# A change to a kernel

A Trainium2 kernel in raw Bass. Each change is traced through the code before it is run; then its result is given, and at the end why.

## The inputs

From the reference program:

~~~python
kernel_name = 'mk_gnn_preln_d2_gnn_r32_00f11a'
~~~

The reference program's inputs, by name, type and shape:

~~~text
x: float32 [3125, 256]
src: int32 [53125]
dst: int32 [53125]
edge_attr_64: float32 [53125, 64]
edge_weight: float32 [53125]
L0_gnn_w1: float32 [64, 256]
L0_gnn_b1: float32 [256]
L0_gnn_w2: float32 [256, 256]
L0_gnn_b2: float32 [256]
L0_gnn_ln_w: float32 [256]
L0_gnn_ln_b: float32 [256]
L0_gnn_wq: float32 [256, 256]
L0_gnn_bq: float32 [256]
L0_gnn_wk: float32 [256, 256]
L0_gnn_bk: float32 [256]
L0_gnn_wv: float32 [256, 256]
L0_gnn_bv: float32 [256]
L0_gnn_wo: float32 [256, 256]
L0_gnn_bo: float32 [256]
L0_gnn_gate: float32 [1]
L1_gnn_W: float32 [256, 256]
L1_gnn_a_l: float32 [1, 4, 64]
L1_gnn_a_r: float32 [1, 4, 64]
~~~

## The kernel

This version passes the check below. Parts that the changes do not touch are left out, as marked.

~~~python
from contextlib import ExitStack
import numpy as np
import concourse.bass as bass
from concourse import mybir
ALU = mybir.AluOpType
ACT = mybir.ActivationFunctionType
AX = mybir.AxisListType
DVE = mybir.EngineType.DVE
PE = mybir.EngineType.PE
ACT_ENGINE = mybir.EngineType.Activation
F32 = mybir.dt.float32
BF16 = mybir.dt.bfloat16
I32 = mybir.dt.int32
P = 128
# ... lines 15 to 21 left out
class Step:
    def __init__(self, k, u, unroll, total):
        self.k, self.u, self.unroll, self.total = k, u, unroll, total
    def back(self, d):
        return Step(self.k, self.u - d, self.unroll, self.total)
    @property
    def n(self):
        return self.k * self.unroll + self.u
    def real(self):
        return not isinstance(self.k, int) or 0 <= self.n < self.total
    def first(self, count):
        return isinstance(self.k, int) and self.n < count
    def slot(self, ring):
# ... lines 35 to 43 stand in the diff
    for k in range(head):
        turn(k, unroll)
    if tail > head:
        with eng.Fori(head, tail) as k:
            turn(k, unroll)
    for k in range(tail, -(-(total + lag) // unroll)):
        turn(k, min(unroll, total + lag - k * unroll))
def gnn_kernel(nc, x, src, dst, edge_attr_64, edge_weight, w1, b1, w2, b2, ln_w, ln_b, wq, bq, wk, bk,
               wv, bv, wo, bo, gate, W, a_l, a_r, out):
    N, H = x.shape
    E, RBF = edge_attr_64.shape
    NH0 = 8
    HD0 = H // NH0
    _, NH1, HD1 = a_l.shape
    HE = HD1 + 1
    NT = -(-N // P)
    NLAST = N - (NT - 1) * P
# ... lines 61 to 68 stand in the diff
    NG = (E + NT * (GE - 1)) // GE
    NG = -(-NG // 4) * 4
    NS = NG * GE
    MINUSED = -(-E // GE)
    REC = H + 4
    KVX = 3 * H
# ... lines 75 to 86 stand in the diff
    with ExitStack() as ctx:
        def sb(name, shape, dt=F32):
            return ctx.enter_context(nc.sbuf_tensor(name, shape, dt))
        def sem(name):
            return ctx.enter_context(nc.semaphore(name))
        iota1 = sb("iota1", [P, P])
        iota_g = sb("iota_g", [P, NG])
        row_no = sb("row_no", [P, 1])
        ident = sb("ident", [P, P])
        ident_b = sb("ident_b", [P, P], BF16)
        upper = sb("upper", [P, P])
        ones = sb("ones", [P, P])
        w1_sb = sb("w1_sb", [P, H])
        w2_sb = sb("w2_sb", [P, 2, H])
        wqkv = sb("wqkv", [P, 2, KVX])
# ... lines 102 to 104 left out
        bqkv = sb("bqkv", [P, KVX])
        b2_bc = sb("b2_bc", [P, H])
        lnw_bc = sb("lnw_bc", [P, H])
        lnb_bc = sb("lnb_bc", [P, H])
        bo_bc = sb("bo_bc", [P, H])
# ... lines 110 to 112 left out
        xs = sb("xs", [P, NT, H])
        hq = sb("hq", [P, NT, H])
        mv = sb("mv", [P, NT, 2])
        rstd = sb("rstd", [P, NT])
        nmr = sb("nmr", [P, NT])
# ... lines 118 to 136 stand in the diff
        meta_s = sb("meta_s", [P, NG, GJ, 2])
        arena_n = 13056
        arena = sb("arena", [P, arena_n])
        at = [0]
        def carve(n):
            v = arena[:, at[0]:at[0] + n]
            at[0] += n
            assert at[0] <= arena_n, at[0]
            return v
        rbf = carve(2 * COLS * RBF).rearrange("p (s c n) -> p s c n", s=2, c=COLS)
# ... lines 147 to 151 left out
        src_i = carve(CC).bitcast(I32)
        dst_i = carve(CC).bitcast(I32)
        cut_in = carve(CC)
        part_i = carve(CC).bitcast(I32)
        pos_f = carve(CC)
# ... lines 157 to 165 stand in the diff
        kvx_low = carve(4 * GJ * KVX).rearrange("p (s c n) -> p s c n", s=4, c=GJ)
        kvx_high = work[:, NT * H:NT * H + 4 * GJ * KVX].rearrange("p (s c n) -> p s c n", s=4, c=GJ)
        assert 4 * GJ * KVX <= NT * NH1 * HE
# ... lines 169 to 171 left out
        at[0] = 0
# ... lines 173 to 181 left out
        at[0] = 0
# ... lines 183 to 207 left out
        seen = sb("seen", [P, NH1, ME, ME])
# ... lines 209 to 220 left out
        selcol = sb("selcol", [P, NH1])
        sel = sb("sel", [P, NH1, P], BF16)
# ... lines 223 to 228 stand in the diff
                S[name] = sem(name)
            return S[name]
        block = ctx.enter_context(nc.Block())
        def alone(eng):
            eng.sem_inc(s("waited_" + ("pool" if eng is nc.gpsimd else "dve")), 1)
        def tiles_of(eng, k, lag, count=8):
# ... lines 235 to 245 left out
        def rows_base(r):
            return 32 * (NG // 8) if r < 8 else 16 * 4 * (QUADS // 8)
        def batch(st):
# ... lines 249 to 254 stand in the diff
        def row_bc(v, n):
            return v.partition_broadcast(P)
        @block.sync
# ... lines 258 to 276 stand in the diff
                sp.dma_start(bqkv[:, i * H:(i + 1) * H], row_bc(v, H)).then_inc(s("w_in"), 16)
            for t, v in ((b2_bc, b2), (lnw_bc, ln_w), (lnb_bc, ln_b), (bo_bc, bo)):
                sp.dma_start(t[:, :], row_bc(v, H)).then_inc(s("w_in"), 16)
            for t, v in ((al_bc, a_l), (ar_bc, a_r)):
                sp.dma_start(t[:, :], row_bc(v.rearrange("a h d -> (a h d)"), H)).then_inc(s("w_in"), 16)
            for t, w in ((w2_sb, w2), (wo_sb, wo), (W_sb, W)):
                sp.dma_start(t[:, :, :], chunks(w)).then_inc(s("w_in"), 16)
            for half in range(2):
                sp.dma_start(w1_sb[half * RBF:(half + 1) * RBF, :], w1[:, :]).then_inc(s("w_in"), 16)
# ... lines 286 to 324 stand in the diff
                if not st.first(8):
                    sp.wait_ge(s("msgP_ready"), st.n - 7)
                sp.dma_start(recB[:, st.slot(8), :, :].rearrange("p c n -> p (c n)"),
                             rec_dram[bass.ds(st.n * GE, GE), :].rearrange("(p j) n -> p (j n)", j=GJ)).then_inc(
# ... lines 329 to 341 left out
            for i in range(0, NT - 1, 4):
                sp.wait_ge(s("out_ready"), i + 4)
                sp.dma_start(out[i * P:(i + 4) * P, :].rearrange("(t p) n -> p t n", p=P),
                             xs[:, i:i + 4, :]).then_inc(s("out_stored"), 16)
            sp.wait_ge(s("out_ready"), NT)
            sp.dma_start(out[(NT - 1) * P:N, :], xs[0:NLAST, NT - 1, :]).then_inc(s("out_stored"), 16)
# ... lines 348 to 387 stand in the diff
            def scatter(st):
                st = st.back(2)
# ... lines 390 to 394 left out
                for c in range(4):
                    pool.indirect_dma_start(
                        rec_dram[:, :], bass.IndirectOffsetOnAxis(ap=idxA[:, st.slot(8), c:c + 1], axis=0),
# ... lines 398 to 405 stand in the diff
                pool.wait_ge(s("idxB_ready"), st.n + 1)
# ... lines 407 to 438 left out
            def gather1(st):
# ... lines 440 to 446 left out
                for j in range(GJ):
                    pool.indirect_dma_start(
                        row1_g[:, st.slot(16), j, :], None, row1_dram[:, :],
                        bass.IndirectOffsetOnAxis(ap=idxC[:, batch(st).slot(4), st.u % BG, j:j + 1], axis=0)).then_inc(
                            rows_in(st.slot(16)), 16)
# ... lines 452 to 457 stand in the diff
            def relu_h(st):
                i = st.n
                act.activation(hq[:, bass.ds(i, 1), :].rearrange("p a n -> p (a n)"),
                               xs[:, bass.ds(i, 1), :].rearrange("p a n -> p (a n)"), ACT.Relu,
                               bias=nmr[:, bass.ds(i, 1)], scale=rstd[:, bass.ds(i, 1)]).then_inc(s("h_ready"), 1)
            run(act, NT, 5, 0, relu_h)
# ... lines 464 to 491 stand in the diff
                    act.wait_ge(s("hid_mm"), st.n + 1)
# ... lines 493 to 498 left out
                if c.real():
                    act.wait_ge(s("metaA_ready"), c.n + 1)
                    for t in range(2):
                        act.wait_ge(s("recA_ready"), 2 * c.n + t + 1)
                        for i in (2 * t, 2 * t + 1):
# ... lines 504 to 510 stand in the diff
                    act.activation(away[:, st.slot(2), j, :], iota1[:, :], ACT.Abs, bias=srcB[:, st.slot(8), j:j + 1],
                                   scale=-1.0).then_inc(away_ready, 1)
# ... lines 513 to 655 left out
        def _(dve):
            made = [0]
            def link(ins):
# ... lines 659 to 673 stand in the diff
                dve.wait_ge(s("row_stats"), turn * NT)
                for i in range(NT):
                    ins = dve.bn_aggr(mv[:, i, :], st6[:, i, :])
                link(ins)
            def stats(turn, source, ready):
                def one(st):
                    if ready is not None:
                        dve.wait_ge(ready, st.n + 1)
                    dve.bn_stats(tile(st6, st.n), tile(source, st.n)).then_inc(s("row_stats"), 1)
                run(dve, NT, 5, 0, one)
                aggregate(turn)
            def rstds(n):
                dve.tensor_scalar(rstd[:, :], mv[:, :, 1], EPS, None, ALU.add).then_inc(s("var"), 1)
                dve.wait_ge(s("std"), n)
                link(dve.reciprocal(rstd[:, :], rstd[:, :]))
# ... lines 689 to 782 stand in the diff
                    if not st.first(8):
                        dve.wait_ge(s(f"scattered{r}"), 64 * st.turn(8))
                    dve.tensor_copy(recA[:, r, :, H:REC], meta_in[:, bass.ds(st.n * 4, 4), :]).then_inc(
                        s("metaA_ready"), 1)
                    for t in range(2):
                        dve.wait_ge(s("row_mm"), 2 * st.n + t + 1)
                        dve.tensor_tensor(recA[:, r, 2 * t:2 * t + 2, 0:H],
                                          ps[:, 5 + t, :].rearrange("p (c n) -> p c n", c=2),
# ... lines 791 to 801 stand in the diff
            tiles = {}
            def layer0(st):
                a, b, c = st.back(3), st.back(4), st.back(6)
# ... lines 805 to 836 left out
                if b.real():
                    dve.wait_ge(s("attn"), nb + 1)
                    dve.tensor_tensor(heads(msgA[:, rb, :, :]), heads(v_b),
                                      attn[:, :, :].unsqueeze(3).to_broadcast([P, GJ, NH0, HD0]),
                                      ALU.mult).then_inc(s("msgA_ready"), 1)
                if a.real():
                    dve.wait_ge(s("qk_cut"), na + 1)
# ... lines 844 to 850 stand in the diff
                    dve.wait_ge(s("wo_mm"), i + 1)
                    dve.tensor_tensor(tile(xs, i), tile(xs, i), ps[:, 1 + st.slot(2), 0:H], ALU.add).then_inc(s("x1"), 1)
                st = st.back(1)
# ... lines 854 to 890 left out
            for part in range(3):
                piece = parts[:, :, part * NH1:(part + 1) * NH1]
                link(dve.tensor_copy(piece, left))
                if part < 2:
# ... lines 895 to 901 stand in the diff
            dve.tensor_copy(gt_x[:, 0:1, 0:1], own[:, 0:1, 0:1])
# ... lines 903 to 995 left out
            def finish(st):
                i = st.n
                for h in range(NH1):
                    cols = slice(h * HD1, (h + 1) * HD1)
                    ins = dve.scalar_tensor_tensor(tile(xs, i)[:, cols], tile(acc1, i)[:, h * HE:h * HE + HD1],
                                                   tile(den, i)[:, h:h + 1], tile(xs, i)[:, cols], ALU.mult, ALU.add)
                ins.then_inc(s("out_ready"), 1)
            run(dve, NT, 5, 0, finish)
        @block.tensor
        def _(pe):
# ... lines 1006 to 1052 stand in the diff
                if st1.real():
                    n, r = st1.n, st1.slot(2)
# ... lines 1055 to 1066 left out
                if st2.real():
                    n, r = st2.n, st2.slot(2)
                    pe.wait_ge(s("hidT"), 2 * n + 2)
                    for t in range(2):
                        if not st2.first(1):
                            pe.wait_ge(s("recA_ready"), 2 * n + t - 1)
                        for half in range(2):
                            for m in range(2):
                                ins = pe.matmul(ps[:, 5 + t, half * H:(half + 1) * H],
                                                hidT[:, r, m, half, t * P:(t + 1) * P], w2_sb[:, m, :],
                                                start=m == 0, stop=m == 1)
                        ins.then_inc(s("row_mm"), 1)
# ... lines 1079 to 1085 stand in the diff
                if not st.first(2):
                    pe.wait_ge(copied, n - 1)
# ... lines 1088 to 1230 left out
~~~

## The check

Each version is built for the chip and then run in the instruction-level simulator with its race detector on. The run must end, and the outputs must be finite and agree with the reference within bounds. A version can fail by a data race, a semaphore race, a deadlock, NaN or inf, wrong values, a read of memory that it has not written, or a refusal by the build. The simulator fills memory that was never written with NaN and refuses most reads of bytes that still belong to an earlier tile. The race detector takes semaphore waits and drains, with what follows from them, as order. Queue order serves between TensorE's matmuls and transposes, except in the row-tile case below; on another engine it does not order a compute instruction's write after an earlier compute instruction's read, whatever the distance. It also counts as data races, when nothing orders them, two engines on one PSUM bank and 32-partition quadrant, reads included; two matmuls from different row tiles of one tiling mode into one bank and quadrant; and two Pool instructions in which different Q7 cores both read or both write the same 16 partitions, the cores being counted from each operand's start partition. A wait on an engine's compute instruction covers its earlier compute instructions. Most reads of SBUF or PSUM bytes last written under another tensor's name are refused, padding included.

## Change 1, to the kernel above

~~~diff
--- before.py
+++ after.py
@@ -35,9 +35,9 @@
         return self.u % ring
     def turn(self, ring):
         return self.k * (self.unroll // ring) + self.u // ring
-def run(eng, total, unroll, lag, body):
+def run(eng, total, unroll, lag, body, hold=0):
     head = min(-(-(lag + max(unroll, 4)) // unroll), total // unroll)
-    tail = total // unroll
+    tail = total // unroll - hold
     def turn(k, steps):
         for u in range(steps):
             body(Step(k, u, unroll, total))
@@ -61,8 +61,11 @@
     COLS = 16
     NBLK = -(-E // (P * COLS))
     CC = NBLK * COLS
-    REST = E - (NBLK - 1) * P * COLS
-    RP, RR = REST // COLS, REST % COLS
+    FIRST = E - (P - 1) * CC
+    ROT, PART = FIRST // COLS * COLS, FIRST % COLS
+    HEAD = CC - ROT
+    PADS = P * CC - E
+    FULLP = P // 16 * 16 - 16
     QUADS = CC // 4
     GJ = 2
     GE = GJ * P
@@ -75,12 +78,14 @@
     HR = NH1 * HE
     HP = HR + NH1
     ROW1 = HP + 3 * NH1 // 2
-    SKIP = 65536.0
+    MARK = 131072.0
+    SKIP = 262144.0
     BG = 4
     NB = NG // BG
     ME = BG + 1
     PARTS = 3 * NH1
-    assert NS < SKIP and N < NT * P and QUADS % 8 == 0 and NT % 5 == 0 and NT % 4 == 1
+    assert NS < 65536 and N < NT * P and QUADS % 8 == 0 and NT % 5 == 0 and NT % 4 == 1
+    assert 0 < FIRST <= CC and 0 < PART and PADS <= COLS * 16 and 4 * NT <= QUADS and PADS + ROT <= CC
     rec_dram = nc.dram_tensor("sorted_edges", [NS + NT * GE, REC], F32, kind="Internal").ap()
     kvx_dram = nc.dram_tensor("node_kvx", [N, KVX], F32, kind="Internal").ap()
     row1_dram = nc.dram_tensor("node_row1", [N, ROW1], F32, kind="Internal").ap()
@@ -118,19 +123,30 @@
         st6 = sb("st6", [P, NT, 6])
         work = sb("work", [P, NT * CC + NT * CC // 2])
         oh = work[:, NT * CC:].bitcast(BF16).rearrange("p (b c) -> p b c", b=NT)
-        rank = work[:, 0:NT * CC].rearrange("p (b c) -> p b c", b=NT)
+        row_of = work[0:NT, 0:NT * P // 2].bitcast(BF16).rearrange("p (b m) -> p b m", b=NT)
+        at0 = NT * P // 2
+        col_of = work[:, at0:at0 + NT * NT // 2 + 1].bitcast(BF16)
+        at0 += NT * NT // 2 + 1
+        below = work[:, at0:at0 + P // 2].bitcast(BF16)
+        at0 += P // 2
+        ahead, base = work[0:NT, at0:at0 + CC], work[0:NT, at0 + CC:at0 + 2 * CC]
+        at0 += 2 * CC
+        base_hi, base_lo = (work[0:NT, v:v + CC // 2].bitcast(BF16) for v in (at0, at0 + CC // 2))
+        at0 += CC
+        pos_odd = work[:, at0:at0 + CC]
+        at0 += CC
+        assert at0 <= NT * H
         acc0 = work[:, 0:NT * H].rearrange("p (t n) -> p t n", t=NT)
         acc1 = work[:, NT * H:NT * (H + NH1 * HE)].rearrange("p (t n) -> p t n", t=NT)
         hl = sb("hl", [P, NT, NH1])
         den = sb("den", [P, NT, NH1])
         tile_f = sb("tile_f", [P, CC])
         pos_i = sb("pos_i", [P, CC], I32)
-        cnt = sb("cnt", [P, NT])
-        tot_i = sb("tot_i", [P, NT], I32)
-        nch = sb("nch", [P, NT])
-        gend = sb("gend", [P, NT])
-        off = sb("off", [P, NT])
-        zg_f = sb("zg_f", [P, 3 * NT])
+        tot_i = sb("tot_i", [P, 1], I32)
+        nch = sb("nch", [P, 1])
+        gend = sb("gend", [P, 1])
+        off = sb("off", [P, 1])
+        zg_f = sb("zg_f", [P, 3])
         zg_i = sb("zg_i", [P, NT], I32)
         gt_f = sb("gt_f", [P, NG])
         gt_i = sb("gt_i", [P, 16 + NG + 24], I32)
@@ -157,9 +173,9 @@
         zrows = carve(GJ * REC)
         meta_in = carve(4 * CC).rearrange("p (c n) -> p c n", n=4)
         at[0] = rows_at
-        kvx_st = carve(4 * KVX).rearrange("p (s n) -> p s n", s=4)
+        kvx_st = carve(2 * KVX).rearrange("p (s n) -> p s n", s=2)
         xnT = carve(2 * H).rearrange("p (s c e) -> p s c e", s=2, c=2)
-        ended = carve(2 * NG).rearrange("p (s n) -> p s n", s=2)
+        ended = carve(NG)
         assert at[0] <= rows_at + 4 * 4 * REC
         at[0] = 0
         recB = carve(8 * GJ * REC).rearrange("p (s c n) -> p s c n", s=8, c=GJ)
@@ -223,6 +239,7 @@
         ps = ctx.enter_context(nc.psum_tensor("ps", [P, 8, 512], F32))
         tr = (ps[:, 0, 0:2 * P], ps[:, 7, 0:2 * P])
         trh = (ps[0:PARTS, 0, 2 * P:4 * P], ps[0:PARTS, 7, 2 * P:4 * P])
+        beside = (ps[:, 0, 2 * P:4 * P], ps[:, 7, 2 * P:4 * P])
         S = {}
         def s(name):
             if name not in S:
@@ -249,6 +266,8 @@
             return Step(st.k, st.u // BG, 16 // BG, NB)
         def heads_of(rows, st):
             return rows[:, st.slot(4), :].rearrange("p (h d) -> p h d", d=HE)[:, :, 0:HD1]
+        def node_of(st):
+            return Step(st.k, st.u // 4, 2, NT), st.u % 4
         def kvx_g(st):
             r = st.slot(8)
             return kvx_low[:, r, :, :] if r < 4 else kvx_high[:, r - 4, :, :]
@@ -258,19 +277,42 @@
         def _(sp):
             def chunks(w):
                 return w.rearrange("(c p) n -> p c n", p=P)
+            def edge_rows(v):
+                return (v[0:FULLP * CC].rearrange("(p c) -> p c", c=CC),
+                        v[FULLP * CC:(P - 1) * CC].rearrange("(p c) -> p c", c=CC),
+                        v[E - (P - FULLP) * CC:E].rearrange("(p c) -> p c", c=CC))
+            def load_edges(t, v, done):
+                most, more, last = edge_rows(v)
+                sp.dma_start(t[0:FULLP, 0:HEAD], most[:, ROT:CC]).then_inc(done, 16)
+                sp.dma_start(t[0:FULLP, HEAD:CC], most[:, 0:ROT]).then_inc(done, 16)
+                sp.dma_start(t[FULLP:P - 1, 0:HEAD], more[:, ROT:CC]).then_inc(done, 16)
+                sp.dma_start(t[FULLP:P, HEAD:CC], last[:, PADS:PADS + ROT]).then_inc(done, 16)
+                sp.dma_start(t[P - 1:P, 0:PART], v[E - PART:E].rearrange("(p j) -> p j", p=1)).then_inc(done, 16)
             sp.wait_ge(s("edge_fill"), 3)
-            whole = (NBLK - 1) * P * COLS
-            for t, v in ((src_i, src), (dst_i, dst), (cut_in, edge_weight)):
-                tv = t[:, :].rearrange("p (b j) -> p b j", j=COLS)
-                sp.dma_start(tv[:, 0:NBLK - 1, :],
-                             v[0:whole].rearrange("(b p j) -> p b j", p=P, j=COLS)).then_inc(s("edges_in"), 16)
-                sp.dma_start(tv[0:RP, NBLK - 1, :],
-                             v[whole:whole + RP * COLS].rearrange("(p j) -> p j", j=COLS)).then_inc(s("edges_in"), 16)
-                sp.dma_start(tv[RP:RP + 1, NBLK - 1, 0:RR],
-                             v[whole + RP * COLS:E].rearrange("(p j) -> p j", p=1)).then_inc(s("edges_in"), 16)
-            sp.wait_ge(s("x_fill"), 1)
+            load_edges(src_i, src, s("src_in"))
+            sp.wait_ge(s("edge_fill"), 4)
             sp.dma_start(xs[:, 0:NT - 1, :], x[0:(NT - 1) * P, :].rearrange("(t p) n -> p t n", p=P)).then_inc(s("x_in"), 16)
             sp.dma_start(xs[0:NLAST, NT - 1, :], x[(NT - 1) * P:N, :]).then_inc(s("x_in"), 16)
+            load_edges(dst_i, dst, s("edges_in"))
+            load_edges(cut_in, edge_weight, s("edges_in"))
+            def load_rbf(q):
+                if q >= 2:
+                    sp.wait_ge(s("rbf_used"), 4 * q - 4)
+                most, more, last = (
+                    edge_attr_64[a:b, :].rearrange("(p c) n -> p c n", c=CC)
+                    for a, b in ((0, FULLP * CC), (FULLP * CC, (P - 1) * CC), (E - (P - FULLP) * CC, E)))
+                c0, done = (ROT + q * COLS) % CC, s(f"rbf_in{q % 2}")
+                sp.dma_start(rbf[0:FULLP, q % 2, :, :], most[:, c0:c0 + COLS, :]).then_inc(done, 16)
+                if c0 >= ROT:
+                    sp.dma_start(rbf[FULLP:P - 1, q % 2, :, :], more[:, c0:c0 + COLS, :]).then_inc(done, 16)
+                else:
+                    sp.dma_start(rbf[FULLP:P, q % 2, :, :], last[:, PADS + c0:PADS + c0 + COLS, :]).then_inc(done, 16)
+                if q == 0:
+                    sp.dma_start(rbf[P - 1:P, 0, 0:PART, :],
+                                 edge_attr_64[E - PART:E, :].rearrange("(p j) n -> p j n", p=1)).then_inc(done, 16)
+            sp.wait_ge(s("edge_fill"), 5)
+            load_rbf(0)
+            load_rbf(1)
             for i, w in enumerate((wk, wv, wq)):
                 sp.dma_start(wqkv[:, :, i * H:(i + 1) * H], chunks(w)).then_inc(s("w_in"), 16)
             for i, v in enumerate((bk, bv, bq)):
@@ -286,39 +328,24 @@
             with nc.allow_non_contiguous_dma(reason="256 values, once"):
                 sp.dma_start(b1_sb[:, :], b1.rearrange("(c p) -> p c", p=P)).then_inc(s("w_in"), 16)
             sp.dma_start(gate_bc[:, :], row_bc(gate, 1)).then_inc(s("w_in"), 16)
-            sp.wait_ge(s("const"), 3)
+            sp.wait_ge(s("const"), 2)
             sp.dma_start(rec_dram[MINUSED * GE:NS, :].rearrange("(g p j) n -> p g (j n)", p=P, j=GJ),
                          zrows[:, :].unsqueeze(1).to_broadcast([P, NG - MINUSED, GJ * REC])).then_inc(s("zeroed"), 16)
-            def load_rbf(st):
-                if not st.first(2):
-                    sp.wait_ge(s("rbf_used"), 4 * st.n - 4)
-                sp.dma_start(rbf[:, st.slot(2), :, :],
-                             edge_attr_64[bass.ds(st.n * (P * COLS), P * COLS), :].rearrange(
-                                 "(p j) n -> p j n", j=COLS)).then_inc(s(f"rbf_in{st.slot(2)}"), 16)
-            for i in range(2):
-                load_rbf(Step(0, i, 2, NBLK - 1))
-            def store_kvx(st):
-                i = st.n
-                sp.wait_ge(s("xn_ready"), i + 1)
-                sp.wait_ge(s("kv_ready"), i + 1)
-                rows = NLAST if isinstance(i, int) and i == NT - 1 else P
-                sp.dma_start(kvx_dram[bass.ds(i * P, rows), :], kvx_st[0:rows, st.slot(4), :]).then_inc(
-                    s(f"kvx_out{st.slot(4)}"), 16)
-                g = sp.value_load(zg_i[0:1, bass.ds(i, 1)], min_val=0, max_val=NG + NT - 1)
+            def zero_last(st):
+                g = sp.value_load(zg_i[0:1, bass.ds(st.n, 1)], min_val=0, max_val=NG + NT - 1)
                 sp.dma_start(rec_dram[bass.ds(g * GE, GE), :].rearrange("(p j) n -> p (j n)", j=GJ),
                              zrows[:, :]).then_inc(s("zeroed"), 16)
             sp.wait_ge(s("zg_ready"), 1)
-            run(sp, NT, 4, 0, lambda st: store_kvx(st) if st.real() else None)
-            for i in range(2, NBLK - 1):
-                load_rbf(Step(i // 2, i % 2, 2, NBLK - 1))
-            last = (NBLK - 1) % 2
-            sp.wait_ge(s("rbf_used"), 4 * (NBLK - 1) - 4)
-            sp.dma_start(rbf[0:RP, last, :, :],
-                         edge_attr_64[whole:whole + RP * COLS, :].rearrange("(p j) n -> p j n", j=COLS)).then_inc(
-                             s(f"rbf_in{last}"), 16)
-            sp.dma_start(rbf[RP:RP + 1, last, 0:RR, :],
-                         edge_attr_64[whole + RP * COLS:E, :].rearrange("(p j) n -> p j n", p=1)).then_inc(
-                             s(f"rbf_in{last}"), 16)
+            run(sp, NT, 5, 0, zero_last)
+            for i in range(NBLK):
+                if i < NT:
+                    sp.wait_ge(s("xn_ready"), i + 1)
+                    sp.wait_ge(s("node_out"), 4 * i + 3)
+                    rows = NLAST if i == NT - 1 else P
+                    sp.dma_start(kvx_dram[i * P:i * P + rows, :], kvx_st[0:rows, i % 2, :]).then_inc(
+                        s(f"kvx_out{i % 2}"), 16)
+                if i + 2 < NBLK:
+                    load_rbf(i + 2)
             for r in range(8):
                 sp.wait_ge(s(f"scattered{r}"), 16 * 4 * (QUADS // 8))
             def load_rec(st):
@@ -348,40 +375,23 @@
             sp.wait_ge(s("out_stored"), 16 * (NT // 4 + 1))
         @block.gpsimd
         def _(pool):
-            pool.memset(src_i[:, :], NT * P + P).then_inc(s("edge_fill"), 1)
-            pool.memset(dst_i[:, :], 0).then_inc(s("edge_fill"), 1)
-            pool.memset(cut_in[:, :], 0.0).then_inc(s("edge_fill"), 1)
-            pool.memset(xs[:, NT - 1, :], 0.0).then_inc(s("x_fill"), 1)
+            pool.memset(src_i[P - 32:P, 0:HEAD], NT * P + P).then_inc(s("edge_fill"), 1)
+            pool.memset(dst_i[P - 32:P, 0:HEAD], 0).then_inc(s("edge_fill"), 1)
+            pool.memset(cut_in[P - 32:P, 0:HEAD], 0.0).then_inc(s("edge_fill"), 1)
             pool.iota(iota1[:, :], [[1, P]], base=1, channel_multiplier=0,
                       allow_small_or_imprecise_dtypes=True).then_inc(s("iota"), 1)
             pool.iota(row_no[:, :], [[0, 1]], base=1, channel_multiplier=1,
                       allow_small_or_imprecise_dtypes=True).then_inc(s("iota"), 1)
+            pool.memset(xs[:, NT - 1, :], 0.0).then_inc(s("edge_fill"), 1)
+            pool.memset(col_of[:, 0:NT * NT], 0.0).then_inc(s("col_of"), 1)
+            pool.wait_ge(s("col_of"), 1)
+            pool.memset(col_of[:, 0:NT * NT:NT + 1], 1.0).then_inc(s("col_of"), 1)
+            pool.memset(rbf[P - 32:P, :, :, :], 0.0).then_inc(s("edge_fill"), 1)
             pool.iota(iota_g[:, :], [[1, NG]], base=0, channel_multiplier=0,
                       allow_small_or_imprecise_dtypes=True).then_inc(s("iota"), 1)
             pool.memset(ones[:, :], 1.0).then_inc(s("const"), 1)
-            pool.memset(gt_i[:, :], 0).then_inc(s("gt_fill"), 1)
             pool.memset(zrows[:, :], 0.0).then_inc(s("const"), 1)
-            pool.memset(meta_in[:, :, :], 0.0).then_inc(s("const"), 1)
-            def residual(st):
-                i = st.n
-                pool.wait_ge(s("h_ready"), i + 1)
-                alone(pool)
-                pool.tensor_tensor(xs[:, bass.ds(i, 1), :].rearrange("p a n -> p (a n)"),
-                                   xs[:, bass.ds(i, 1), :].rearrange("p a n -> p (a n)"),
-                                   hq[:, bass.ds(i, 1), :].rearrange("p a n -> p (a n)"), ALU.add).then_inc(
-                                       s("xh"), 1)
-            run(pool, NT, 5, 0, residual)
-            pool.wait_ge(s("w_in"), 16 * 19)
-            def affine(st):
-                i = st.n
-                xn = kvx_st[:, st.slot(4), 2 * H:3 * H]
-                pool.wait_ge(s("xn_norm"), i + 1)
-                alone(pool)
-                pool.tensor_tensor(xn, xn, lnw_bc[:, :], ALU.mult).then_inc(s("xn_w"), 1)
-                pool.wait_ge(s("xn_w"), i + 1)
-                alone(pool)
-                pool.tensor_tensor(xn, xn, lnb_bc[:, :], ALU.add).then_inc(s("xn_ready"), 1)
-            run(pool, NT, 4, 0, lambda st: affine(st) if st.real() else None)
+            pool.memset(gt_i[:, :], 0).then_inc(s("const"), 1)
             pool.wait_ge(s("pos_ready"), 1)
             pool.memset(acc0[:, :, :], 0.0).then_inc(s("acc0_zero"), 1)
             pool.wait_ge(s("zeroed"), 16 * (NT + 1))
@@ -398,8 +408,9 @@
                         recA[:, st.slot(8), c, :], None, bounds_check=NS - 1, oob_is_err=False).then_inc(
                             s(f"scattered{st.slot(8)}"), 16)
             run(pool, QUADS, 8, 2, scatter)
-            for r in range(4):
-                pool.wait_ge(s(f"kvx_out{r}"), 16 * ((NT - r + 3) // 4))
+            pool.wait_ge(s("node_out"), 4 * NT)
+            for r in range(2):
+                pool.wait_ge(s(f"kvx_out{r}"), 16 * ((NT - r + 1) // 2))
             for r in range(8):
                 pool.wait_ge(s(f"scattered{r}"), 16 * 4 * (QUADS // 8))
             def gather0(st):
@@ -452,6 +463,9 @@
             run(pool, NG, 16, 0, gather1)
         @block.scalar
         def _(act):
+            act.wait_ge(s("ident"), 1)
+            act.activation(row_of, ident[0:NT, 0:NT].unsqueeze(2).to_broadcast([NT, NT, P]), ACT.Copy).then_inc(
+                s("row_of"), 1)
             act.wait_ge(s("var"), 1)
             act.activation(rstd[:, :], rstd[:, :], ACT.Sqrt).then_inc(s("std"), 1)
             act.wait_ge(s("nmr"), 1)
@@ -464,28 +478,23 @@
             act.wait_ge(s("var"), 2)
             act.activation(rstd[:, :], rstd[:, :], ACT.Sqrt).then_inc(s("std"), 1)
             act.wait_ge(s("nmr"), 2)
-            def node0(st):
-                b = st.back(2)
-                if b.real():
-                    act.wait_ge(s("xn_tr"), b.n + 1)
-                    if not b.first(2):
-                        act.wait_ge(s("qkv_mm"), b.n - 1)
-                    act.copy(xnT[:, b.slot(2), :, :], tr[b.slot(2)].rearrange(
-                        "p (c e) -> p c e", c=2)).then_inc(s("xnT"), 1)
-                if st.real():
-                    i, r = st.n, st.slot(4)
-                    if not st.first(4):
-                        act.wait_ge(s(f"kvx_out{r}"), 16 * st.turn(4))
-                    act.activation(kvx_st[:, r, 2 * H:3 * H], hq[:, bass.ds(i, 1), :].rearrange("p a n -> p (a n)"),
-                                   ACT.Identity, bias=nmr[:, bass.ds(i, 1)], scale=rstd[:, bass.ds(i, 1)]).then_inc(
-                                       s("xn_norm"), 1)
-            run(act, NT, 4, 2, node0)
+            def norm(node):
+                if not node.first(2):
+                    act.wait_ge(s(f"kvx_out{node.slot(2)}"), 16 * node.turn(2))
+                act.activation(kvx_st[:, node.slot(2), 2 * H:3 * H],
+                               hq[:, bass.ds(node.n, 1), :].rearrange("p a n -> p (a n)"), ACT.Identity,
+                               bias=nmr[:, bass.ds(node.n, 1)], scale=rstd[:, bass.ds(node.n, 1)]).then_inc(
+                                   s("xn_norm"), 1)
+            norm(Step(0, 0, 2, NT))
             act.wait_ge(s("pos_ready"), 1)
             def mlp(st):
                 if st.real():
                     if not st.first(8):
                         act.wait_ge(s(f"scattered{st.slot(8)}"), 64 * st.turn(8))
                     act.copy(idxA[:, st.slot(8), :], pos_i[:, bass.ds(st.n * 4, 4)]).then_inc(s("idxA_ready"), 1)
+                node, phase = node_of(st)
+                if phase == 1 and node.real() and node.back(-1).real():
+                    norm(node.back(-1))
                 c = st.back(2)
                 st = st.back(1)
                 if st.real():
@@ -504,7 +513,7 @@
                             row = recA[:, c.slot(8), i, :]
                             ins = act.activation(row[:, 0:H], row[:, 0:H], ACT.Copy, scale=row[:, H:H + 1])
                     ins.then_inc(s("rows_cut"), 1)
-            run(act, QUADS, 8, 2, mlp)
+            run(act, QUADS, 8, 2, mlp, hold=1)
             def one_hot_away(st, src_ready, away_ready):
                 act.wait_ge(src_ready, st.n + 1)
                 for j in range(GJ):
@@ -659,15 +668,12 @@
                 made[0] += 1
                 ins.then_inc(s("chain"), 1)
                 dve.wait_ge(s("chain"), made[0])
-            dve.wait_ge(s("iota"), 3)
+            dve.wait_ge(s("iota"), 2)
             dve.tensor_scalar(ident[:, :], iota1[:, :], row_no[:, 0:1], None, ALU.is_equal).then_inc(s("ident"), 1)
+            dve.tensor_scalar(upper[:, :], iota1[:, :], row_no[:, 0:1], None, ALU.is_gt).then_inc(s("ident"), 1)
             dve.tensor_scalar(ident_b[:, :], iota1[:, :], row_no[:, 0:1], None, ALU.is_equal).then_inc(s("ident"), 1)
-            dve.tensor_scalar(upper[:, :], iota1[:, :], row_no[:, 0:1], None, ALU.is_gt).then_inc(s("ident"), 1)
-            dve.wait_ge(s("ident"), 3)
-            link(dve.reduce_sum(selcol[:, :], ident[:, 0:PARTS].rearrange("p (a h) -> p h a", h=NH1), axis=AX.X))
-            dve.wait_ge(s("const"), 1)
-            for h in range(NH1):
-                dve.tensor_scalar(sel[:, h, :], ones[:, :], selcol[:, h:h + 1], None, ALU.mult).then_inc(s("sel"), 1)
+            dve.wait_ge(s("ident"), 2)
+            dve.scalar_tensor_tensor(below, ident[:, :], MARK, upper[:, :], ALU.mult, ALU.add).then_inc(s("ident"), 1)
             def tile(t, i):
                 return t[:, bass.ds(i, 1), :].rearrange("p a n -> p (a n)")
             def aggregate(turn):
@@ -689,94 +695,126 @@
                 dve.scalar_tensor_tensor(nmr[:, :], mv[:, :, 0], -1.0, rstd[:, :], ALU.mult, ALU.mult).then_inc(
                     s("nmr"), 1)
                 dve.wait_ge(s("nmr"), n)
-            dve.wait_ge(s("edges_in"), 16 * 9)
-            dve.wait_ge(s("const"), 3)
+            dve.wait_ge(s("src_in"), 16 * 5)
             link(dve.tensor_single_scalar(part_i[:, :], src_i[:, :], 7, ALU.arith_shift_right))
             link(dve.tensor_copy(tile_f[:, :], part_i[:, :]))
+            for b in range(NT):
+                dve.tensor_scalar(oh[:, b, :], tile_f[:, :], float(b), None, ALU.is_equal).then_inc(s("oh"), 1)
+            held = ps[0:NT, 7, 0:CC]
+            dve.wait_ge(s("sort_mm"), 1)
+            dve.wait_ge(s("const"), 2)
+            link(dve.tensor_tensor_scan(ahead, held, zrows[0:NT, 0:CC], 0.0, ALU.add, ALU.max))
+            link(dve.tensor_scalar(tot_i[0:NT, :], ahead[:, CC - 1:CC], float(GE - 1), None, ALU.add))
+            link(dve.tensor_single_scalar(tot_i[0:NT, :], tot_i[0:NT, :], 8, ALU.arith_shift_right))
+            dve.tensor_copy(nch[0:NT, :], tot_i[0:NT, :]).then_inc(s("sort_col"), 1)
+            dve.wait_ge(s("sort_mm"), 2)
+            gst = ps[0:NT, 6, 0:1]
+            link(dve.tensor_scalar(off[0:NT, :], gst, float(GE), None, ALU.mult))
+            link(dve.scalar_tensor_tensor(base, ahead, off[0:NT, 0:1], held, ALU.add, ALU.subtract))
+            dve.tensor_copy(base_hi, base).then_inc(s("base"), 1)
+            dve.wait_ge(s("base"), 1)
+            dve.tensor_tensor(base_lo, base, base_hi, ALU.subtract).then_inc(s("base"), 1)
+            last_g, keep, spare = (zg_f[0:NT, v:v + 1] for v in range(3))
+            dve.wait_ge(s("sort_col"), 1)
+            link(dve.tensor_tensor(gend[0:NT, :], gst, nch[0:NT, :], ALU.add))
+            dve.tensor_scalar(ended[0:NT, :], iota_g[0:NT, :], gend[0:NT, 0:1], None, ALU.is_ge).then_inc(s("sort_col"), 1)
+            dve.tensor_scalar(spare, row_no[0:NT, :], float(NG - 1), None, ALU.add)
+            dve.tensor_scalar(keep, nch[0:NT, :], 1.0, None, ALU.min)
+            link(dve.tensor_scalar(last_g, gend[0:NT, :], -1.0, None, ALU.add))
+            link(dve.scalar_tensor_tensor(keep, last_g, float(MINUSED), keep, ALU.is_lt, ALU.mult))
+            link(dve.tensor_tensor(last_g, last_g, spare, ALU.subtract))
+            link(dve.tensor_tensor(last_g, last_g, keep, ALU.mult))
+            dve.tensor_tensor(last_g, last_g, spare, ALU.add).then_inc(s("sort_col"), 1)
+            def pick(b):
+                held_b = ps[:, b % 6, 0:CC]
+                best = (pos_f[:, :], pos_odd)[b % 2]
+                dve.wait_ge(s("slots"), b + 1)
+                if b < 2:
+                    dve.tensor_copy(best, held_b).then_inc(s("picked"), 1)
+                else:
+                    dve.wait_ge(s("picked"), b - 1)
+                    dve.tensor_tensor(best, best, held_b, ALU.max).then_inc(s("picked"), 1)
+            for b in range(4):
+                pick(b)
+            dve.wait_ge(s("sort_mm"), 3)
+            dve.tensor_copy(zg_i[0:1, :], ps[0:1, 6, 8:8 + NT]).then_inc(s("zg_ready"), 1)
+            for b in range(4, 8):
+                pick(b)
+            dve.wait_ge(s("sort_mm"), 4)
+            dve.wait_ge(s("const"), 3)
+            dve.tensor_scalar(gt_i[:, 16:16 + NG], ps[:, 7, 0:NG], float(NT - 1), None, ALU.min).then_inc(
+                s("gt_ready"), 1)
+            dve.tensor_scalar(gt_f[:, :], ps[:, 7, 0:NG], float(NT - 1), None, ALU.min).then_inc(s("gt_ready"), 1)
+            for b in range(8, NT):
+                pick(b)
+            link(dve.tensor_scalar(tile_f[:, :], tile_f[:, :], float(NT) - 0.5, SKIP, ALU.is_gt, ALU.mult))
+            dve.wait_ge(s("picked"), NT)
+            link(dve.tensor_tensor(pos_f[:, :], pos_f[:, :], pos_odd, ALU.max))
+            dve.scalar_tensor_tensor(pos_i[:, :], pos_f[:, :], -MARK, tile_f[:, :], ALU.add, ALU.add).then_inc(
+                s("pos_ready"), 1)
+            dve.wait_ge(s("x_in"), 32)
+            stats(1, xs, None)
+            rstds(1)
+            dve.wait_ge(s("edges_in"), 16 * 10)
             link(dve.tensor_single_scalar(part_i[:, :], src_i[:, :], P - 1, ALU.bitwise_and))
             dve.tensor_scalar(meta_in[:, :, 1], part_i[:, :], 1.0, None, ALU.add).then_inc(s("meta_in"), 1)
             dve.tensor_copy(meta_in[:, :, 2], dst_i[:, :]).then_inc(s("meta_in"), 1)
             dve.tensor_copy(meta_in[:, :, 0], cut_in[:, :]).then_inc(s("meta_in"), 1)
             dve.tensor_scalar(meta_in[:, :, 3], cut_in[:, :], float(HD0) ** -0.5, None, ALU.mult).then_inc(s("meta_in"), 1)
-            for b in range(NT):
-                ins = dve.tensor_scalar(oh[:, b, :], tile_f[:, :], float(b), None, ALU.is_equal)
-            link(ins)
-            dve.wait_ge(s("x_in"), 32)
-            stats(1, xs, None)
-            rstds(1)
-            for b in range(NT):
-                ins = dve.tensor_tensor_scan(rank[:, b, :], oh[:, b, :], oh[:, b, :], 0.0, ALU.add, ALU.max)
-            link(ins)
-            dve.tensor_copy(cnt[:, :], rank[:, :, CC - 1]).then_inc(s("cnt_ready"), 1)
+            dve.wait_ge(s("ident"), 3)
+            link(dve.reduce_sum(selcol[:, :], ident[:, 0:PARTS].rearrange("p (a h) -> p h a", h=NH1), axis=AX.X))
+            dve.wait_ge(s("const"), 1)
+            for h in range(NH1):
+                dve.tensor_scalar(sel[:, h, :], ones[:, :], selcol[:, h:h + 1], None, ALU.mult).then_inc(s("sel"), 1)
             stats(2, hq, s("h_ready"))
             dve.wait_ge(s("h_ready"), NT)
             rstds(2)
-            dve.wait_ge(s("cnt_mm"), 1)
-            tot, pre = ps[:, 5, 0:NT], ps[:, 5, NT:2 * NT]
-            link(dve.tensor_scalar(tot_i[:, :], tot, float(GE - 1), None, ALU.add))
-            link(dve.tensor_single_scalar(tot_i[:, :], tot_i[:, :], 8, ALU.arith_shift_right))
-            link(dve.tensor_copy(nch[:, :], tot_i[:, :]))
-            link(dve.tensor_tensor_scan(gend[:, :], nch[:, :], nch[:, :], 0.0, ALU.add, ALU.max))
-            link(dve.tensor_tensor(off[:, :], gend[:, :], nch[:, :], ALU.subtract))
-            link(dve.scalar_tensor_tensor(off[:, :], off[:, :], float(GE), pre, ALU.mult, ALU.add))
-            spare, keep = zg_f[:, NT:2 * NT], zg_f[:, 2 * NT:3 * NT]
-            dve.tensor_scalar(spare, iota_g[:, 0:NT], float(NG), None, ALU.add)
-            dve.tensor_scalar(keep, nch[:, :], 1.0, None, ALU.min)
-            link(dve.tensor_scalar(zg_f[:, 0:NT], gend[:, :], -1.0, None, ALU.add))
-            link(dve.scalar_tensor_tensor(keep, zg_f[:, 0:NT], float(MINUSED), keep, ALU.is_lt, ALU.mult))
-            link(dve.tensor_tensor(zg_f[:, 0:NT], zg_f[:, 0:NT], spare, ALU.subtract))
-            link(dve.tensor_tensor(zg_f[:, 0:NT], zg_f[:, 0:NT], keep, ALU.mult))
-            dve.tensor_tensor(zg_i[:, :], zg_f[:, 0:NT], spare, ALU.add).then_inc(s("zg_ready"), 1)
-            for b in range(2):
-                dve.tensor_scalar(ended[:, b, :], iota_g[:, :], gend[:, b:b + 1], None, ALU.is_ge).then_inc(s("ended"), 1)
-            for b in range(2, NT):
-                dve.wait_ge(s("ended"), b - 1)
-                dve.scalar_tensor_tensor(ended[:, b % 2, :], iota_g[:, :], gend[:, b:b + 1], ended[:, b % 2, :],
-                                         ALU.is_ge, ALU.add).then_inc(s("ended"), 1)
-            dve.wait_ge(s("ended"), NT)
-            link(dve.tensor_tensor(gt_f[:, :], ended[:, 0, :], ended[:, 1, :], ALU.add))
-            dve.wait_ge(s("gt_fill"), 1)
-            dve.tensor_scalar(gt_i[:, 16:16 + NG], gt_f[:, :], float(NT - 1), None, ALU.min).then_inc(s("gt_ready"), 1)
-            dve.wait_ge(s("gt_ready"), 1)
-            link(dve.tensor_scalar(tile_f[:, :], tile_f[:, :], float(NT) - 0.5, SKIP, ALU.is_gt, ALU.mult))
             dve.wait_ge(s("w_in"), 16 * 19)
-            def slots(c):
-                part = rank[:, :, bass.ds(c * COLS, COLS)]
-                yield dve.tensor_tensor(part, part, off[:, :].unsqueeze(2).to_broadcast([P, NT, COLS]),
-                                        ALU.add).then_inc(s("slot_steps"), 1)
-                dve.wait_ge(s("slot_steps"), 2 * c + 1)
-                yield dve.tensor_tensor(part, part, oh[:, :, bass.ds(c * COLS, COLS)], ALU.mult).then_inc(
-                    s("slot_steps"), 1)
-                dve.wait_ge(s("slot_steps"), 2 * c + 2)
-                yield dve.reduce_sum(pos_f[:, bass.ds(c * COLS, COLS)], part.rearrange("p b c -> p c b"),
-                                     axis=AX.X).then_inc(s("slots"), 1)
-            def node0(st):
-                i, r = st.n, st.slot(2)
-                steps = slots(i)
-                next(steps)
-                dve.wait_ge(s("qkv_mm"), i + 1)
-                dve.tensor_tensor(kvx_st[:, st.slot(4), 0:2 * H], ps[:, 1 + r, :], bqkv[:, 0:2 * H],
-                                  ALU.add).then_inc(s("kv_ready"), 1)
-                next(steps)
-                dve.wait_ge(s("xh"), i + 1)
-                dve.tensor_tensor(tile(hq, i), ps[:, 3 + r, 0:H], bqkv[:, 2 * H:3 * H], ALU.add).then_inc(
-                    s("q_ready"), 1)
-                next(steps)
-            run(dve, NT, 4, 0, lambda st: node0(st) if st.real() else None)
-            for c in range(NT, CC // COLS):
-                for _ in slots(c):
-                    pass
-            dve.wait_ge(s("slots"), CC // COLS)
-            dve.scalar_tensor_tensor(pos_i[:, :], pos_f[:, :], -1.0, tile_f[:, :], ALU.add, ALU.add).then_inc(
-                s("pos_ready"), 1)
+            def affine(node, part):
+                xn = kvx_st[:, node.slot(2), 2 * H:3 * H]
+                if part == 0:
+                    dve.wait_ge(s("xn_norm"), node.n + 1)
+                    dve.tensor_tensor(xn, xn, lnw_bc[:, :], ALU.mult).then_inc(s("xn_w"), 1)
+                else:
+                    dve.wait_ge(s("xn_w"), node.n + 1)
+                    dve.tensor_tensor(xn, xn, lnb_bc[:, :], ALU.add).then_inc(s("xn_ready"), 1)
+            for part in range(2):
+                affine(Step(0, 0, 2, NT), part)
+            def node_out(node, phase, r):
+                if phase == 0:
+                    out_ap = xnT[:, node.slot(2), :, :].rearrange("p c e -> p (c e)")
+                    dve.tensor_copy(out_ap, beside[r]).then_inc(s("node_out"), 1)
+                elif phase == 3:
+                    dve.wait_ge(s("xh"), node.n + 1)
+                    dve.tensor_tensor(tile(hq, node.n), beside[r], bqkv[:, 2 * H:3 * H], ALU.add).then_inc(
+                        s("node_out"), 1)
+                else:
+                    cols = slice((phase - 1) * H, phase * H)
+                    dve.tensor_tensor(kvx_st[:, node.slot(2), cols], beside[r], bqkv[:, cols], ALU.add).then_inc(
+                        s("node_out"), 1)
+            def with_input(node, phase):
+                i = node.n
+                if phase == 0:
+                    dve.tensor_tensor(tile(xs, i), tile(xs, i), tile(hq, i), ALU.add).then_inc(s("xh"), 1)
+                elif phase == 1:
+                    dve.wait_ge(s("xh"), i + 1)
+                    dve.tensor_tensor(tile(xs, i), tile(xs, i), bo_bc[:, :], ALU.add).then_inc(s("xhb"), 1)
             def mlp(st):
+                node, phase = node_of(st)
                 if st.real():
                     r = st.slot(2)
+                    if node.real() and node.back(-1).real() and phase >= 2:
+                        affine(node.back(-1), phase - 2)
                     dve.wait_ge(s("rbf_used"), st.n + 1)
+                    if node.real():
+                        dve.wait_ge(s("node_mm"), st.n + 1)
                     if not st.first(2):
                         dve.wait_ge(s("hid_mm"), st.n - 1)
                     dve.tensor_copy(rbfT[:, r, :, :], tr[r].rearrange(
                         "p (c e) -> p c e", c=2)).then_inc(s("rbfT"), 1)
+                    if node.real():
+                        node_out(node, phase, r)
+                        with_input(node, phase)
                 st = st.back(2)
                 if st.real():
                     r = st.slot(8)
@@ -791,11 +829,7 @@
                                           b2_bc[:, :].unsqueeze(1).to_broadcast([P, 2, H]),
                                           ALU.add).then_inc(s("recA_ready"), 1)
             dve.wait_ge(s("meta_in"), 4)
-            for r in range(4):
-                dve.wait_ge(s(f"kvx_out{r}"), 16 * ((NT - r + 3) // 4))
-            run(dve, QUADS, 8, 2, mlp)
-            dve.tensor_tensor(xs[:, :, :], xs[:, :, :], bo_bc[:, :].unsqueeze(1).to_broadcast([P, NT, H]),
-                              ALU.add).then_inc(s("xhb"), 1)
+            run(dve, QUADS, 8, 2, mlp, hold=1)
             dve.wait_ge(s("acc0_zero"), 1)
             def heads(v):
                 return v.rearrange("p c (h d) -> p c h d", d=HD0)
@@ -844,7 +878,7 @@
                     dve.tensor_reduce(smax[:, ra, :], sc[:, ra, :, :], AX.X, ALU.max, negate=True).then_inc(
                         s("sc_ready"), 1)
             run(dve, NG, 8, 7, layer0)
-            dve.wait_ge(s("xhb"), 1)
+            dve.wait_ge(s("xhb"), NT)
             def node1(st):
                 if st.real():
                     i = st.n
@@ -895,7 +929,7 @@
                     link(dve.tensor_tensor(hr_rest[:, part, :, :], left, piece, ALU.subtract))
                     left = hr_rest[:, part, :, :]
             dve.sem_inc(s("hr_parts"), 1)
-            link(dve.tensor_scalar(gt_f[:, :], gt_f[:, :], float(NT - 1), None, ALU.min))
+            dve.wait_ge(s("gt_ready"), 2)
             own = gt_f.rearrange("p (b g) -> p b g", g=BG)
             dve.tensor_copy(gt_x[:, :, 1:ME], own)
             dve.tensor_copy(gt_x[:, 1:NB, 0], own[:, 0:NB - 1, BG - 1])
@@ -1006,47 +1040,70 @@
             def transposes(r, a, b, done):
                 pe.transpose(tr[r][:, 0:P], a, ident[:, :])
                 pe.transpose(tr[r][:, P:2 * P], b, ident[:, :]).then_inc(done, 1)
+            pe.wait_ge(s("col_of"), 2)
+            for b in range(NT):
+                pe.wait_ge(s("oh"), b + 1)
+                ins = pe.matmul(ps[0:NT, 7, 0:CC], col_of[:, b * NT:(b + 1) * NT], oh[:, b, :], start=b == 0,
+                                stop=b == NT - 1)
+            ins.then_inc(s("sort_mm"), 1)
             pe.wait_ge(s("ident"), 3)
-            pe.wait_ge(s("cnt_ready"), 1)
-            pe.wait_ge(s("const"), 3)
-            pe.matmul(ps[:, 5, 0:NT], ones[:, :], cnt[:, :], start=True, stop=True)
-            pe.matmul(ps[:, 5, NT:2 * NT], upper[:, :], cnt[:, :], start=True, stop=True).then_inc(s("cnt_mm"), 1)
+            pe.wait_ge(s("sort_col"), 1)
+            pe.matmul(ps[0:NT, 6, 0:1], upper[0:NT, 0:NT], nch[0:NT, :], start=True, stop=True).then_inc(s("sort_mm"), 1)
+            pe.wait_ge(s("ident"), 4)
+            pe.wait_ge(s("row_of"), 1)
+            pe.wait_ge(s("base"), 2)
+            def slots(b):
+                if b >= 6:
+                    pe.wait_ge(s("picked"), b - 5)
+                held_b = ps[:, b % 6, 0:CC]
+                pe.matmul(held_b, below, oh[:, b, :], start=True, stop=False)
+                pe.matmul(held_b, row_of[:, b, :], base_hi, start=False, stop=False)
+                pe.matmul(held_b, row_of[:, b, :], base_lo, start=False, stop=True).then_inc(s("slots"), 1)
+            for b in range(4):
+                slots(b)
+            pe.wait_ge(s("sort_col"), 3)
+            pe.matmul(ps[0:1, 6, 8:8 + NT], zg_f[0:NT, 0:1], ident[0:NT, 0:NT], start=True, stop=True).then_inc(
+                s("sort_mm"), 1)
+            for b in range(4, 8):
+                slots(b)
+            pe.wait_ge(s("const"), 1)
+            pe.wait_ge(s("sort_col"), 2)
+            pe.matmul(ps[:, 7, 0:NG], ones[0:NT, :], ended[0:NT, :], start=True, stop=True).then_inc(s("sort_mm"), 1)
+            for b in range(8, NT):
+                slots(b)
             pe.wait_ge(s("w_in"), 16 * 19)
-            def node0(st):
-                if st.real():
-                    i, r = st.n, st.slot(2)
-                    pe.wait_ge(s("xn_ready"), i + 1)
-                    if not st.first(2):
-                        pe.wait_ge(s("xnT"), i - 1)
-                    xn = kvx_st[:, st.slot(4), 2 * H:3 * H]
-                    transposes(r, xn[:, 0:P], xn[:, P:2 * P], s("xn_tr"))
-                st = st.back(1)
-                if st.real():
-                    i, r = st.n, st.slot(2)
-                    pe.wait_ge(s("xnT"), i + 1)
-                    if not st.first(2):
-                        pe.wait_ge(s("q_ready"), i - 1)
+            pe.wait_ge(s("picked"), NT)
+            pe.wait_ge(s("zg_ready"), 1)
+            pe.wait_ge(s("gt_ready"), 2)
+            def project(node, phase, r):
+                if phase == 0:
+                    xn = kvx_st[:, node.slot(2), 2 * H:3 * H]
+                    pe.wait_ge(s("xn_ready"), node.n + 1)
+                    pe.transpose(beside[r][:, 0:P], xn[:, 0:P], ident[:, :])
+                    pe.transpose(beside[r][:, P:2 * P], xn[:, P:2 * P], ident[:, :]).then_inc(s("node_mm"), 1)
+                else:
+                    pe.wait_ge(s("node_out"), 4 * node.n + 1)
                     for c in range(2):
-                        pe.matmul(ps[:, 1 + r, :], xnT[:, r, c, :], wqkv[:, c, 0:2 * H], start=c == 0, stop=c == 1)
-                    for c in range(2):
-                        ins = pe.matmul(ps[:, 3 + r, 0:H], xnT[:, r, c, :], wqkv[:, c, 2 * H:3 * H],
+                        ins = pe.matmul(beside[r], xnT[:, node.slot(2), c, :], wqkv[:, c, (phase - 1) * H:phase * H],
                                         start=c == 0, stop=c == 1)
-                    ins.then_inc(s("qkv_mm"), 1)
-            run(pe, NT, 4, 1, node0)
-            pe.wait_ge(s("q_ready"), NT)
+                    ins.then_inc(s("node_mm"), 1)
             def mlp8(k2, u):
                 st = Step(k2, u, 8, QUADS)
                 q = st
                 if q.real():
                     n, r = q.n, q.slot(2)
                     par, qq = u // 4 % 2, u % 4
+                    node, phase = node_of(q)
                     if qq == 0:
-                        last = isinstance(k2, int) and n == QUADS - 4
-                        pe.wait_ge(s(f"rbf_in{par}"), k2 * 16 + 16 + (16 if last else 0))
+                        pe.wait_ge(s(f"rbf_in{par}"), k2 * 32 + 32 + (16 if par == 0 else 0))
                     if not q.first(2):
                         pe.wait_ge(s("rbfT"), n - 1)
+                        if not isinstance(k2, int) or n - 1 <= 4 * NT:
+                            pe.wait_ge(s("node_out"), n - 1)
                     transposes(r, rbf[:, par, 4 * qq:4 * qq + 2, :].rearrange("p c n -> p (c n)"),
                                rbf[:, par, 4 * qq + 2:4 * qq + 4, :].rearrange("p c n -> p (c n)"), s("rbf_used"))
+                    if node.real():
+                        project(node, phase, r)
                 mlp_rest(st)
             def mlp_rest(st):
                 st1 = st.back(1)
@@ -1079,7 +1136,7 @@
             run8(pe, QUADS, mlp8)
             pe.wait_ge(s("recA_ready"), 2 * QUADS)
             pe.wait_ge(s("hidT"), 2 * QUADS)
-            pe.wait_ge(s("gt_ready"), 1)
+            pe.wait_ge(s("node_out"), 4 * NT)
             def one_hot_T(st, made, copied, done):
                 n, r, r8 = st.n, st.slot(2), st.slot(8)
                 pe.wait_ge(made, n + 1)
~~~

### Trace

1. Hunks in order.
- `run`: `hold` shortens the `Fori`.
- Constants: `FIRST, ROT, PART, HEAD, PADS, FULLP`=112, `MARK`, `SKIP`; new asserts.
- `work` views: `row_of, col_of, below, ahead, base, base_hi/lo, pos_odd`; sort tiles shrink to columns.
- `kvx_st` 2 slots, `ended` one row.
- `beside`: columns 256:512 of banks 0 and 7.
- `node_of`: node = n//4, phase = n%4.
- SP loads: `load_edges`, `load_rbf`, `src_in`, `edge_fill` 3/4/5.
- SP: `const` 2, `zero_last`, kvx stores.
- Pool: partial memsets, `col_of`, iota order; residual and affine removed.
- Pool: `node_out`, `kvx_out` waits.
- ACT: `row_of`, `norm`, `hold=1`.
- DVE: `iota` 2, `ident` order, `below`.
- DVE sort on banks 0–7; `affine`, `node_out`, `with_input`; `xhb`, `gt_ready` counts.
- PE: sort matmuls, `slots`, `project`, rbf waits.

2. Edge loads. `load_edges` has 5 DMAs: `src_in` 80, `edges_in` 160, both matched. Partitions 112..126 take edges from p·CC. `last` starts at E−16·CC = 112·CC − PADS, so offset PADS puts its rows on p·CC. Row 127 holds FIRST edges: ROT of them at columns HEAD:CC, PART at 0:PART; PART:HEAD keeps the memset made on partitions 96:128. Every byte is written. `edge_fill` comes from Pool alone: src, dst, cut =3, xs =4, rbf =5, and each SP wait names the right one.

3. rbf counts. Each q issues 2 DMAs (32), and q=0 a third. Parity 0 after q=2k: 32k+48; parity 1: 32k+32. PE waits `k2 * 32 + 32 + (16 if par == 0 else 0)`. Both agree. Load q waits `rbf_used` 4q−4, which covers the PE steps of q−2, and those follow the previous wait on that semaphore. Pad cells of partition 127 hold zeros or older rbf data, both finite.

4. Is `iota_g` ordered before its first read? Pool now issues `iota1`, `row_no` (iota=2), later `iota_g` (iota=3). DVE waits only `dve.wait_ge(s("iota"), 2)`. The read is `tensor_scalar(ended[0:NT, :], iota_g...)`. Before it stands `dve.wait_ge(s("const"), 2)`, which is the `zrows` memset, issued after the `iota_g` instruction. A wait on an engine's compute instruction covers its earlier compute instructions, so this closes.

5. `ended` lives in the arena at `rows_at`, after `kvx_st` and `xnT`. PE reads it in the `sort_mm` 4 matmul; DVE waits `sort_mm` 4 before `pos_ready` and before its recA writes. `kvx_st` and `xnT` are another matter: `at[0] = rows_at`, with `assert at[0] <= rows_at + 4 * 4 * REC`. So they overlay four slots of 4·REC in the rows region, which has the shape of recA slots (`recA[:, r, c, :]`, 4 rows of REC). The old code had `for r in range(4): dve.wait_ge(s(f"kvx_out{r}"), ...)` before `run(dve, QUADS, 8, 2, mlp)`, which is the wait that such an overlay needs, and it is removed. With H=256: REC=260, bound 4160; old use 4·768+512+2·NG = 3584+2·NG, new use 2048+NG. Now the node pipeline runs inside the mlp loop, while DVE writes `recA[:, r, ...]` with r = `st.slot(8)`. If recA's eight slots include `rows_at`.., then recA writes fall on live `kvx_st`. The carving of recA and the definition of `rows_at` (lines 147–151) are left out and unchanged by the diff; the printed lines do not settle it.

6. What the printed lines allow for that layout: arena 13056. rbf 2·16·64 = 2048; eight recA slots 8320; rbfT, hidT about 512+1024·2; CC columns about 9·CC plus zrows 520. NT%5==0, NT%4==1 gives NT=25 or 45; `4 * NT <= QUADS` gives CC ≥ 400; a bank limits CC ≤ 512. With CC=416: 9·416 = 3744, +520+2048 = 6312, leaving 6744, less than 8320. So eight fp32 recA slots do not all fit in the arena beside these, and the region at `rows_at` of 4·4·REC = 4160 is half of recA (6312+4160 = 10472, +2560 = 13032 ≤ 13056, a near-exact fit with rbfT 512 and hidT 2048). The other half would lie elsewhere, yet `recA[:, r, :, H:REC]` indexes one view with `slot(8)`. With CC=320 (old sizes permitting NT≤20 fails the asserts) no alternative appears; one 8-slot view of 8320 needs 9·CC+2568+other ≤ 4736, CC ≤ 240, against CC ≥ 400. So an eight-slot recA is a separate tensor or outside this carve, and what occupies the 4160 at `rows_at` is not fixed by the printed lines. A leftover reservation from a four-slot ring fits the 13032 sum; the overlay is then not a fault.

7. DVE neighbours without a link. `tensor_scalar(spare...)`, `keep` precede a `link`, which covers them. `part_i` is rewritten by the `bitwise_and` after the linked `tensor_copy` read. `tile_f` is rewritten after the `oh` reads; `sort_mm` 1 follows PE's `oh` NT wait, covering them. `gt_f`, `gt_i` read bank 7 after `sort_mm` 4.

8. PSUM in the sort. Bank 7: DVE's last read of `held` is the linked `base`; PE rewrites after `base` 2. Bank 6: the third matmul writes `ps[0:1, 6, 8:]` after `sort_col` 3, which follows both `gst` reads. `slots(b)` uses bank b%6 after `picked` b−5, the pick of b−6. Deadlock check: PE slots 0–3, `sort_col` 3 (set before picks), slots 4–7 need picked 1, 2; DVE picks 0–3 then `sort_mm` 3. Clear.

9. `work` reuse: Pool's `acc0` memset waits `pos_ready`, which follows `picked` NT and so all slot matmuls.

10. Bank 0/7 in mlp. PE step n writes `tr[r]`, increments `rbf_used`, then `project` writes `beside[r]`. DVE waits `node_mm` n+1 before reading either. PE at n waits `rbfT` n−1 and `node_out` n−1, both of step n−2. After the last node, n=4NT+1 waits 4NT; `hold=1` makes the last trips static for ACT and DVE. PE uses `run8`, left out and without `hold`: if its dynamic loop spans n ≥ 4NT, `node.real()` is true for dynamic k and `project` runs for nodes that do not exist. With NT=25, QUADS=104, the last turn k=12 holds nodes 24 and 25. ACT/DVE tail = 13−1 = 12, so k=12 is static; in dynamic k=11, u≥4, node 23 has successor 24, real. `mlp8`'s old `last` test, `isinstance(k2, int) and n == QUADS - 4`, shows `run8` already keeps the last turn static. Consistent.

11. `kvx_st` slot reuse. `norm(node+1)` waits `kvx_out` 16·turn(2), the store of node−1. For u≥4, back(−1) gives u=2: slot 0, turn k+1, correct. That store waited `node_out` 4i+3, which follows PE's transpose read of xn. DVE's k/v writes follow `xn_norm` through `affine`. `xnT` slot: written for node after `node_mm`, covering node−2's reads.

12. `hq`. `with_input` phase 0 reads `hq` tile; phase 3 writes it after `xh` n+1. ACT's `norm` read is covered by `xn_norm`. `xs` write: ACT's `relu_h` read covered by `h_ready` NT; DVE's stats reads by `row_stats`.

13. SP progress. At i it waits `node_out` 4i+3, then loads q=i+2 needing `rbf_used` 4i+4; PE step 4i+3 needs only q=i. `norm(i+1)` at step 4i+1 needs store i−1, issued earlier. No cycle.

14. Values. `below` = MARK·I + upper, exact in bf16. The position is MARK + count of lower partitions + base; unselected buckets stay under MARK, so max picks right. `base` < 65536 splits into hi and lo exactly (remainder ≤128 in magnitude). Pads give pos−MARK+SKIP ≥ 131072, skipped by the bounds check. Sums stay below 2^24.

15. Weighing. No printed line shows a certain fault. The riskiest access is the `kvx_st`/`xnT` overlay at `rows_at` with the removed `kvx_out` waits; a data race there is possible, but step 6 leaves it unproved. The shared banks 0/7 are closed by `dve.wait_ge(s("node_mm"), st.n + 1)` and `pe.wait_ge(s("node_out"), n - 1)`. Yet the bound of exactly four recA-shaped slots and the removed wait point to an overlay, and a data race is the forecast by a small margin.

Verdict before the run: it fails with a data race (chance of passing: 42 in 100).

### Result

The version failed with a data race.

~~~text
RaceCondition: Serialization hazard (Pool instruction with Q7 core 0 writing SBUF partitions 96-111 then Pool instruction with Q7 core 6 writing SBUF partitions 96-111): the earlier instruction is Pool instruction #7 and engine Pool is only synchronized with Pool instructions through #4 when the current instruction issues; two Q7 cores both reading, or both writing, the same 16 SBUF partitions at the same time can corrupt data and hang the Pool engine (seen on trn2 hardware). Make the Pool engine wait for the earlier instruction's completion before it issues the current one.
Earlier instruction:
I-641 :  PL Memset out=[dt.float32@arena_set+1262976:[[13056, 32], [1, 128]]] mode=Const constant=0  update:S[edge_fill]++1
Current instruction:
I-642 :  PL Iota out=[dt.float32@iota1_set:[[128, 128], [1, 128]]] pattern=[[1, 128]] base=1 channel_multiplier=0  update:S[iota]++1
~~~

## Trying a fix

Both instructions are Pool's: #7 is the memset of 32 partitions by 128 columns just before the first iota, so the `cut_in[P - 32:P, 0:HEAD]` memset; the current one fills `iota1`. Cores are counted from the start partition. In the memset that is 96, so core 0 writes 96-111; in the iota it is 0, so core 6 writes them. Pool is synchronized only through #4. The change set this off by narrowing the fills to `P - 32:P`. The same slip stands twice around the `rbf[P - 32:P, :, :, :]` memset: after the full `col_of` memset, whose second increment Pool never awaits, and before the `iota_g` iota. A repair has to supply a completion wait at each of the three switches; waits keep the narrow fills that the change wants.

~~~diff
--- before.py
+++ after.py
@@ -379,4 +379,5 @@
             pool.memset(dst_i[P - 32:P, 0:HEAD], 0).then_inc(s("edge_fill"), 1)
             pool.memset(cut_in[P - 32:P, 0:HEAD], 0.0).then_inc(s("edge_fill"), 1)
+            pool.wait_ge(s("edge_fill"), 3)
             pool.iota(iota1[:, :], [[1, P]], base=1, channel_multiplier=0,
                       allow_small_or_imprecise_dtypes=True).then_inc(s("iota"), 1)
@@ -387,5 +388,7 @@
             pool.wait_ge(s("col_of"), 1)
             pool.memset(col_of[:, 0:NT * NT:NT + 1], 1.0).then_inc(s("col_of"), 1)
+            pool.wait_ge(s("col_of"), 2)
             pool.memset(rbf[P - 32:P, :, :, :], 0.0).then_inc(s("edge_fill"), 1)
+            pool.wait_ge(s("edge_fill"), 5)
             pool.iota(iota_g[:, :], [[1, NG]], base=0, channel_multiplier=0,
                       allow_small_or_imprecise_dtypes=True).then_inc(s("iota"), 1)
~~~

`edge_fill` 3 covers the three narrow fills, `col_of` 2 covers every full-width instruction before the `rbf` fill, and `edge_fill` 5 covers that fill. All three counts come from earlier Pool instructions, so no cycle forms, and no count moves for SP, PE or DVE. The increments 4 and 5 follow those that SP's first wait counts. The remaining risk is a fault hidden behind this one, above all the unprinted layout at `rows_at` with the removed `kvx_out` waits. Chance of passing: 71 in 100.

The patched version passed the check.

The pass confirms the cause and the three waits together; no run tested one alone, and the patched version was not run on a chip. The patch cures the fault and keeps the narrow fills. The try's "has to supply a completion wait" is too strong: fills that start at partition 0, as before the change, would need no such wait. It gives up only the overlap of Pool instructions at the three switches between fills that start at partition 96 and instructions that start at 0. The layout at `rows_at` was named as a risk from left-out lines, and the run reported no fault there.

## Why change 1 failed

The check's rule decides: two different Q7 cores must not both write the same 16 partitions unordered, here even in different tensors. Before the change the memsets of `src_i`, `dst_i` and `cut_in` covered `[:, :]`, so each partition group stayed with one core.

The message reports corruption and hangs seen on trn2. The Trainium skill, "GPSIMD Engine Reference", agrees that consecutive Pool instructions are no barrier between cores.

The trace in hindsight. The outcome was reached by a wrong cause. Step 15 chose a race from the `kvx_st`/`xnT` overlay at `rows_at` and the removed `kvx_out` waits, resting on left-out lines (steps 5, 6). The patched version keeps both, and the check finds no fault there.

Step 15's "No printed line shows a certain fault" is false: the `cut_in[P - 32:P, 0:HEAD]` memset before the `iota1` iota is one. Step 2 noted "partitions 96:128" without counting cores. Step 6's "NT=25 or 45" omits NT=5, which also meets both conditions. Its layout guess fits the message: 2048+4160+2560+2·416 = 9600. Step 10 inferred what the unprinted `run8` does from the old `last` test; the patched version passes with those lines as they were, which settles that doubt.

To carry over. When a change moves the start partition of a Pool operand, count the Q7 cores from that start and compare with the neighbouring Pool instructions. If different cores both write, or both read, the same 16 partitions, look for a completion wait between them, even when the tensors differ.
